# A change to a kernel

A Trainium2 kernel in Tile for eight cores. Each change is traced through the code before it is run; then its result is given, and at the end why.

## The inputs

From the reference program:

~~~python
kernel_name = 'mk_seq_postln_d1_jaxref_r2_eba977'
~~~

The reference program's inputs, by name, type and shape, before any split over the cores:

~~~text
L0_attn_query: bfloat16 [16, 1024, 512]
L0_attn_key_param: bfloat16 [1, 32, 512]
L0_attn_Wq: bfloat16 [512, 512]
L0_attn_bq: bfloat16 [512]
L0_attn_Wk: bfloat16 [512, 512]
L0_attn_bk: bfloat16 [512]
L0_attn_Wv: bfloat16 [512, 512]
L0_attn_bv: bfloat16 [512]
L0_attn_Wo: bfloat16 [512, 512]
L0_attn_bo: bfloat16 [512]
L0_ffn_Win: bfloat16 [512, 64]
L0_ffn_bin_: bfloat16 [64]
L0_ffn_W1: bfloat16 [64, 16]
L0_ffn_b1: bfloat16 [64, 16]
L0_ffn_W2: bfloat16 [64, 16]
L0_ffn_b2: bfloat16 [64]
L0_ffn_Wout: bfloat16 [64, 512]
L0_ffn_bout: bfloat16 [512]
~~~

## The kernel

This version passes the check below.

~~~python
from contextlib import ExitStack
import numpy as np
from concourse import mybir
from concourse.masks import make_identity
from concourse.replica_groups import get_cc_xor_peer_info
BF = mybir.dt.bfloat16
F32 = mybir.dt.float32
I32 = mybir.dt.int32
ALU = mybir.AluOpType
ACTF = mybir.ActivationFunctionType
AX = mybir.AxisListType
ET = mybir.EngineType
R = 8
G = 2
NT = 16
EPS = 1e-5
SCALE = 1.0 / np.sqrt(32.0)
def input_shard_spec():
    return {"L0_attn_query": (("core_a", "core_b", "hbm"), None, None)}
def kernel(tc, ins, outs):
    nc = tc.nc
    x = ins["L0_attn_query"].rearrange("b t d -> (b t) d")
    out = outs[0].rearrange("b t d -> (b t) d")
    GRP = [list(range(8))]
    W = lambda n: (ins[n][:, :] if len(ins[n].shape) == 2 else ins[n][:] if len(ins[n].shape) == 1 else ins[n])
    es = ExitStack()
    cp = es.enter_context(tc.sbuf_pool(name="const", bufs=1))
    dsts = [cp.tile([128, 7, G, 512], BF, name=f"d{r}") for r in range(R)]
    xs = cp.tile([128, NT, 512], BF, name="xs")
    xT = cp.tile([128, 4, 2048], BF, name="xT")
    ident = cp.tile([128, 128], BF, name="ident")
    make_identity(nc, ident[:])
    ones_bf = cp.tile([128, 128], BF, name="ones_bf")
    nc.vector.memset(ones_bf[:], 1.0)
    Wqk = cp.tile([128, 4, 512], BF, name="Wqk")
    crow = cp.tile([1, 512], BF, name="crow")
    Vbd = cp.tile([128, 16, 128], BF, name="Vbd")
    wo = cp.tile([128, 4, 512], BF, name="wo")
    W2c = cp.tile([128, 4, 66], BF, name="W2c")
    boW = cp.tile([1, 66], BF, name="boW")
    boB = cp.tile([128, 512], BF, name="boB")
    WinX = cp.tile([128, 4, 66], BF, name="WinX")
    Dm = cp.tile([128, 9, 65], BF, name="Dm")
    Tc = cp.tile([128, 8, 128], BF, name="Tc")
    Wx = cp.tile([65, 512], BF, name="Wx")
    binc = cp.tile([128, 1], F32, name="binc")
    cst = cp.tile([65, 1], F32, name="cst")
    epsc = cp.tile([128, 1], F32, name="epsc")
    nc.vector.memset(epsc[:], EPS)
    mask = cp.tile([128, 16, 9], F32, name="mask")
    t9 = [cp.tile([128, 16, 9], F32, name=f"t9{i}") for i in range(2)]
    for t in t9:
        nc.gpsimd.memset(t[:, :, 0:1], -1.0)
    nc.gpsimd.memset(mask[:], 1.0)
    nc.gpsimd.memset(mask[:, :, 0:1], 0.0)
    invk = cp.tile([128, 16, 8], F32, name="invk")
    for j in range(8):
        nc.gpsimd.memset(invk[:, :, j:j + 1], 1.0 / (j + 1))
    wp = es.enter_context(tc.sbuf_pool(name="work", bufs=2))
    pz = es.enter_context(tc.psum_pool(name="pz", bufs=2))
    pt = es.enter_context(tc.psum_pool(name="pt", bufs=1))
    py = es.enter_context(tc.psum_pool(name="py", bufs=3))
    BANK = {'pta': 0, 'po': 0, 'pst': 1, 'pg': 1, 'ps': 2, 'pf': 1}
    def bank(name, shape, dt=F32):
        return pt.tile(shape, dt, name=name, tag="b%d" % BANK[name])
    rot = [0]
    def pprep(shape, dt, name):
        rot[0] += 1
        return pt.tile(shape, dt, name=name, tag="b%d" % (rot[0] % 3 if rot[1:] == [] else 1 + rot[0] % 2))
    S = nc.scalar
    V = nc.vector
    T = nc.tensor
    P = nc.gpsimd
    fl = lambda t: t[:].rearrange("p a b -> p (a b)")
    scr = [dsts[r][:].rearrange("p a b c -> p (a b c)") for r in range(R)]
    def big(r, i, n=512):
        return scr[r][:, i * 512:i * 512 + 4 * n].rearrange("p (k n) -> p k n", k=4)
    wk, wq, wv = big(7, 0), big(7, 4), big(7, 8)
    wqT, woT = big(6, 0), big(6, 4)
    win = scr[6][:, 8 * 512:8 * 512 + 256].rearrange("p (k n) -> p k n", k=4)
    KTb = scr[6][:, 9 * 512:10 * 512].rearrange("p (k n) -> p k n", k=4)
    KT = scr[6][:, 10 * 512:11 * 512].rearrange("p (k j n) -> p k j n", k=4, j=4)
    woutb = scr[5][0:64, 0:512]
    kp = scr[5][0:32, 512:1024]
    brow = scr[5][0:16, 1024:1152]
    borow = scr[5][0:1, 1536:2048]
    bvrow = scr[5][0:1, 2048:2560]
    boutr = scr[5][0:1, 2560:3072]
    on512 = scr[5][:, 3072:3200]
    w1b, b1b, w2b = (scr[5][:, 3200 + 8 * i:3208 + 8 * i] for i in range(3))
    binb = scr[5][:, 3232:3233]
    b2b = scr[5][0:64, 3234:3235]
    S.activation(out=epsc[:, :], in_=epsc[:, :], func=ACTF.Sqrt)
    V.memset(epsc[:], EPS)
    nc.sync.dma_start(out=kp, in_=W("L0_attn_key_param")[0, :, :])
    nc.sync.dma_start(out=wk, in_=W("L0_attn_Wk").rearrange("(k p) n -> p k n", p=128))
    for i, n in enumerate(["bq", "bk", "bv", "bo"]):
        S.dma_start(out=brow[4 * i:4 * i + 4, :], in_=W(f"L0_attn_{n}").rearrange("(k p) -> k p", p=128))
    S.dma_start(out=borow, in_=W("L0_attn_bo").rearrange("(o n) -> o n", o=1))
    S.dma_start(out=bvrow, in_=W("L0_attn_bv").rearrange("(o n) -> o n", o=1))
    nc.sync.dma_start(out=wq, in_=W("L0_attn_Wq").rearrange("(k p) n -> p k n", p=128))
    xsb = xs[:].rearrange("p (h b) d -> p b h d", b=2)
    for hg in range(4):
        for b in range(2):
            o = b * 1024 + hg * 256
            nc.sync.dma_start(out=xsb[:, b, 2 * hg:2 * hg + 2, :], in_=x[o:o + 256, :].rearrange("(h p) d -> p h d", p=128))
    nc.sync.dma_start(out=wv, in_=W("L0_attn_Wv").rearrange("(k p) n -> p k n", p=128))
    nc.sync.dma_start(out=wo[:], in_=W("L0_attn_Wo").rearrange("(k p) n -> p k n", p=128))
    nc.sync.dma_start(out=win, in_=W("L0_ffn_Win").rearrange("(k p) n -> p k n", p=128))
    nc.sync.dma_start(out=woutb, in_=W("L0_ffn_Wout"))
    nc.sync.dma_start(out=boutr, in_=W("L0_ffn_bout").rearrange("(o n) -> o n", o=1))
    for hf in range(2):
        ps = slice(64 * hf, 64 * hf + 64)
        hs = slice(8 * hf, 8 * hf + 8)
        nc.sync.dma_start(out=w1b[ps, :], in_=W("L0_ffn_W1")[:, hs])
        nc.sync.dma_start(out=b1b[ps, :], in_=W("L0_ffn_b1")[:, hs])
        nc.sync.dma_start(out=w2b[ps, :], in_=W("L0_ffn_W2")[:, hs])
        nc.sync.dma_start(out=binb[ps, :], in_=W("L0_ffn_bin_").rearrange("(p o) -> p o", o=1))
    nc.sync.dma_start(out=b2b, in_=W("L0_ffn_b2").rearrange("(p o) -> p o", o=1))
    def pT(shape, dt=F32, name="pp"):
        return pprep(shape, dt, name)
    bcol = cp.tile([128, 4, 4], F32, name="bcol")
    bqb = cp.tile([128, 4], BF, name="bqb")
    kpT = cp.tile([128, 4, 32], BF, name="kpT")
    ktf = cp.tile([128, 4, 32], F32, name="ktf")
    V.memset(KTb, 0.0)
    P.memset(Vbd[:], 0.0)
    pk = pT([128, 4, 32], BF)
    for c in range(4):
        T.transpose(out=pk[:, c, :], in_=kp[:, c * 128:(c + 1) * 128], identity=ident[0:32, 0:32])
    V.tensor_copy(out=kpT[:], in_=pk[:])
    pb = pT([128, 16], BF)
    T.transpose(out=pb[:], in_=brow, identity=ident[0:16, 0:16])
    V.tensor_copy(out=fl(bcol), in_=pb[:])
    V.tensor_copy(out=bqb[:], in_=bcol[:, 0, :])
    pkt = pT([128, 4, 32])
    for k in range(4):
        for c in range(4):
            T.matmul(out=pkt[:, k, :], lhsT=wk[:, c, k * 128:(k + 1) * 128], rhs=kpT[:, c, :], start=(c == 0), stop=(c == 3))
    V.tensor_tensor(out=ktf[:], in0=pkt[:], in1=bcol[:, 1, :].unsqueeze(2).to_broadcast([128, 4, 32]), op=ALU.add)
    for h in range(4):
        q = slice(32 * h, 32 * h + 32)
        V.tensor_scalar(out=KTb[q, :, q], in0=ktf[q, :, :], scalar1=float(SCALE), scalar2=None, op0=ALU.mult)
    for k in range(4):
        pw = pprep([128, 512], BF, "pw")
        for c in range(4):
            T.transpose(out=pw[:, c * 128:(c + 1) * 128], in_=wq[:, c, k * 128:(k + 1) * 128], identity=ident[:])
        S.copy(out=wqT[:, k, :], in_=pw[:])
    for c in range(4):
        pq = pT([128, 512])
        for k in range(4):
            T.matmul(out=pq[:, k * 128:(k + 1) * 128], lhsT=wqT[:, k, c * 128:(c + 1) * 128], rhs=KTb[:, k, :], start=True, stop=True)
        S.copy(out=Wqk[:, c, :], in_=pq[:])
    pc = pT([1, 512])
    for k in range(4):
        T.matmul(out=pc[:, k * 128:(k + 1) * 128], lhsT=bqb[:, k:k + 1], rhs=KTb[:, k, :], start=True, stop=True)
    S.copy(out=crow[:], in_=pc[:])
    pbb = pT([128, 512])
    T.matmul(out=pbb[:], lhsT=ones_bf[0:1, :], rhs=borow, start=True, stop=True)
    S.copy(out=boB[:], in_=pbb[:])
    for h in range(NT):
        ptx = (pprep([128, 4, 128], BF, "ptx") if h % 2 else py.tile([128, 4, 128], BF, name="ptx2", tag="yp"))
        for c in range(4):
            T.transpose(out=ptx[:, c, :], in_=xs[:, h, c * 128:(c + 1) * 128], identity=ident[:])
        (S.copy if h % 3 == 2 else V.tensor_copy)(out=xT[:, :, h * 128:(h + 1) * 128], in_=ptx[:])
    def xbias(lo, hi):
        for h in range(lo, hi):
            P.tensor_tensor(out=xs[:, h, :], in0=xs[:, h, :], in1=boB[:], op=ALU.add)
    for j in range(4):
        P.tensor_copy(out=KT[:, :, j, :], in_=ktf[:])
    xbias(0, 6)
    def prep_v():
        pv = pT([128, 16, 32])
        for c in range(4):
            T.matmul(out=fl(pv), lhsT=KT[:, c, :, :].rearrange("p a b -> p (a b)"), rhs=wv[:, c, :], start=(c == 0), stop=False)
        T.matmul(out=fl(pv), lhsT=ones_bf[0:1, :], rhs=bvrow, start=False, stop=True)
        for j in range(4):
            q = slice(32 * j, 32 * j + 32)
            (S.copy if j % 2 else V.tensor_copy)(out=Vbd[q, :, q], in_=pv[q, :, :])
    def prep_wo():
        for c in range(4):
            pw = pprep([128, 512], BF, "pw")
            for k in range(4):
                T.transpose(out=pw[:, k * 128:(k + 1) * 128], in_=wo[:, k, c * 128:(c + 1) * 128], identity=ident[:])
            (S.copy if c % 2 else V.tensor_copy)(out=woT[:, c, :], in_=pw[:])
    def prep_win():
        V.memset(on512, 1.0 / 512)
        pm = pT([128, 64])
        for c in range(4):
            T.matmul(out=pm[:], lhsT=on512, rhs=win[:, c, :], start=(c == 0), stop=(c == 3))
        V.memset(WinX[:, :, 64:65], 1.0)
        V.memset(WinX[:, :, 65:66], 0.0)
        V.tensor_tensor(out=WinX[:, :, 0:64], in0=win, in1=pm[:].unsqueeze(1).to_broadcast([128, 4, 64]), op=ALU.subtract)
        p2 = pT([128, 4, 65])
        for k in range(4):
            for c in range(4):
                T.matmul(out=p2[:, k, :], lhsT=woT[:, c, k * 128:(k + 1) * 128], rhs=WinX[:, c, 0:65], start=(c == 0), stop=(c == 3))
        S.copy(out=W2c[:, :, 0:65], in_=p2[:])
        V.tensor_tensor(out=W2c[:, :, 65:66], in0=p2[:, :, 64:65], in1=W2c[:, :, 64:65], op=ALU.subtract)
        bob = cp.tile([128, 4], BF, name="bob")
        V.tensor_copy(out=bob[:], in_=bcol[:, 3, :])
        p3 = pT([1, 66])
        for c in range(4):
            T.matmul(out=p3[:], lhsT=bob[:, c:c + 1], rhs=WinX[:, c, :], start=(c == 0), stop=(c == 3))
        V.tensor_copy(out=boW[:], in_=p3[:])
        V.tensor_tensor(out=boW[:, 65:66], in0=p3[:, 64:65], in1=boW[:, 64:65], op=ALU.subtract)
    f8 = lambda name, n=8: cp.tile([128, n], F32, name=name)
    w1f, b1f, w2f, pos, sgn, aw, ws, th, ln, cw = (f8(n) for n in ("w1f", "b1f", "w2f", "pos", "sgn", "aw", "ws", "th", "ln", "cw"))
    aw2 = f8("aw2", 9)
    c0 = f8("c0", 1)
    id2 = cp.tile([128, 65], BF, name="id2")
    chl = cp.tile([128, 2], BF, name="chl")
    def prep_f1():
        P.tensor_copy(out=w1f[:], in_=w1b)
        P.tensor_copy(out=b1f[:], in_=b1b)
        P.tensor_copy(out=w2f[:], in_=w2b)
        P.tensor_copy(out=binc[:], in_=binb)
        P.tensor_scalar(out=pos[:], in0=w1f[:], scalar1=0.0, scalar2=None, op0=ALU.is_ge)
        P.tensor_scalar(out=sgn[:], in0=pos[:], scalar1=2.0, scalar2=-1.0, op0=ALU.mult, op1=ALU.add)
        P.tensor_tensor(out=aw[:], in0=w1f[:], in1=sgn[:], op=ALU.mult)
        P.tensor_scalar(out=aw[:], in0=aw[:], scalar1=1e-6, scalar2=None, op0=ALU.max)
        P.tensor_tensor(out=ws[:], in0=aw[:], in1=sgn[:], op=ALU.mult)
        P.tensor_tensor(out=aw2[:, 0:8], in0=aw[:], in1=w2f[:], op=ALU.mult)
        P.tensor_scalar(out=ln[:], in0=pos[:], scalar1=-1.0, scalar2=None, op0=ALU.add)
        P.tensor_tensor(out=ln[:], in0=ln[:], in1=aw2[:, 0:8], op=ALU.mult)
        P.tensor_tensor(out=cw[:], in0=w2f[:], in1=b1f[:], op=ALU.mult)
        P.tensor_tensor(out=cw[:], in0=cw[:], in1=pos[:], op=ALU.mult)
        P.memset(id2[:, 64:65], 0.0)
        P.tensor_tensor(out=id2[:, 0:64], in0=ident[:, 0:64], in1=ident[:, 64:128], op=ALU.add)
    def prep_f2():
        V.reciprocal(out=ws[:], in_=ws[:])
        V.tensor_reduce(out=aw2[:, 8:9], in_=ln[:], axis=AX.X, op=ALU.add)
        V.tensor_reduce(out=c0[:], in_=cw[:], axis=AX.X, op=ALU.add)
        V.scalar_tensor_tensor(out=th[:], in0=b1f[:], scalar=-1.0, in1=ws[:], op0=ALU.mult, op1=ALU.mult)
        S.copy(out=Tc[:], in_=th[:].unsqueeze(2).to_broadcast([128, 8, 128]))
        for h in range(9):
            P.tensor_scalar(out=Dm[:, h, :], in0=id2[:], scalar1=aw2[:, h:h + 1], scalar2=None, op0=ALU.mult)
        V.tensor_copy(out=chl[:, 0:1], in_=c0[:])
        V.tensor_tensor(out=chl[:, 1:2], in0=c0[:], in1=chl[:, 0:1], op=ALU.subtract)
        pcs = pT([64, 2])
        T.matmul(out=pcs[:], lhsT=id2[:, 0:64], rhs=chl[:], start=True, stop=True)
        V.memset(cst[64:65, :], 1.0)
        V.tensor_tensor(out=cst[0:64, :], in0=pcs[:, 0:1], in1=b2b, op=ALU.add)
        V.tensor_tensor(out=cst[0:64, :], in0=cst[0:64, :], in1=pcs[:, 1:2], op=ALU.add)
    def prep_f3():
        wsum = cp.tile([64, 1], F32, name="wsum")
        bsum = cp.tile([1, 1], F32, name="bsum")
        junkw = cp.tile([64, 512], BF, name="junkw")
        V.tensor_scalar(out=junkw[:], in0=woutb, scalar1=-1.0 / 512, scalar2=0.0, op0=ALU.mult, op1=ALU.add, accum_out=wsum[:])
        V.tensor_scalar(out=junkw[0:1, :], in0=boutr, scalar1=-1.0 / 512, scalar2=0.0, op0=ALU.mult, op1=ALU.add, accum_out=bsum[:])
        P.tensor_scalar(out=Wx[0:64, :], in0=woutb, scalar1=wsum[:], scalar2=None, op0=ALU.add)
        P.tensor_scalar(out=Wx[64:65, :], in0=boutr, scalar1=bsum[:], scalar2=None, op0=ALU.add)
    def newton(d):
        rl = wp.tile([128, 16, 32], F32, name="rl", bufs=1)
        ri = wp.tile([128, 16, 32], F32, name="ri", bufs=1)
        Sm = wp.tile([128, 16], F32, name="nS", bufs=1)
        C = wp.tile([128, 16], F32, name="nC", bufs=1)
        V.tensor_scalar(out=ri[:], in0=d[:], scalar1=0.0, scalar2=None, op0=ALU.is_gt)
        V.tensor_scalar(out=rl[:], in0=d[:], scalar1=0.0, scalar2=None, op0=ALU.max)
        V.tensor_reduce(out=C[:], in_=ri[:], axis=AX.X, op=ALU.add)
        V.tensor_reduce(out=Sm[:], in_=rl[:], axis=AX.X, op=ALU.add)
        V.reciprocal(out=C[:], in_=C[:])
        V.scalar_tensor_tensor(out=Sm[:], in0=Sm[:], scalar=-1.0, in1=C[:], op0=ALU.add, op1=ALU.mult)
        V.tensor_tensor(out=d[:], in0=d[:], in1=Sm[:].unsqueeze(2).to_broadcast([128, 16, 32]), op=ALU.subtract)
    fz = cp.tile([128, 32], F32, name="fz")
    V.memset(fz[:], 0.0)
    LIM = 16.001
    xTj = xT[:].rearrange("p c (n j) -> p c j n", j=16)
    U = [dict() for _ in range(NT)]
    H = [dict() for _ in range(NT)]
    ATs = {}
    def pe_z(n, jlo, jhi):
        k, jh = n // 2, n % 2
        if jlo == 0:
            U[n]["z"] = pz.tile([128, 16, 32], F32, name="zp", tag="z")
        zp = U[n]["z"]
        if jlo == 0:
            T.matmul(out=zp[:].rearrange("p (j h) s -> p j (h s)", j=8), lhsT=ones_bf[0:1, :], rhs=crow[:, k * 64:(k + 1) * 64].unsqueeze(1).to_broadcast([1, 8, 64]), start=True, stop=False)
        for j in range(jlo, jhi):
            for c in range(4):
                T.matmul(out=zp[:, 2 * j:2 * j + 2, :].rearrange("p a b -> p (a b)"), lhsT=xTj[:, c, 8 * jh + j, :], rhs=Wqk[:, c, k * 64:(k + 1) * 64], start=False, stop=(j == 7 and c == 3))
    def dve_max(n, lo, hi):
        for h in range(lo, hi):
            V.max(out=t9[n % 2][:, h, 1:9], in_=U[n]["z"][:, h, :])
    def dve_scan(n):
        cum = U[n]["cum"] = wp.tile([128, 16, 9], F32, name="cum")
        V.tensor_tensor_scan(out=fl(cum), data0=fl(mask), data1=fl(t9[n % 2]), initial=0.0, op0=ALU.mult, op1=ALU.add)
    def pool_mul(n):
        tq = U[n]["tq"] = wp.tile([128, 16, 8], F32, name="tq")
        P.tensor_tensor(out=tq[:], in0=U[n]["cum"][:, :, 1:9], in1=invk[:], op=ALU.mult)
    def dve_red(n):
        tau = U[n]["tau"] = wp.tile([128, 16], F32, name="tau")
        V.tensor_reduce(out=tau[:], in_=U[n]["tq"][:], axis=AX.X, op=ALU.max)
    def dve_d(n):
        d = U[n]["d"] = wp.tile([128, 16, 32], F32, name="d", bufs=4)
        V.tensor_tensor(out=d[:].rearrange("p (h j) s -> p j h s", h=2), in0=U[n]["z"][:].rearrange("p (j h) s -> p j h s", j=8), in1=U[n]["tau"][:].rearrange("p (j h) -> p j h", j=8).unsqueeze(3).to_broadcast([128, 8, 2, 32]), op=ALU.subtract)
    def act_relu(n):
        A = U[n]["A"] = wp.tile([128, 2, 8, 32], BF, name="A", bufs=4)
        U[n]["Av"] = A[:].rearrange("p h j s -> p (h j s)")
        U[n]["dv"] = fl(U[n]["d"])
        U[n]["T"] = wp.tile([128, 1], F32, name="T", bufs=4)
        S.activation(out=U[n]["Av"], in_=U[n]["dv"], func=ACTF.Relu, accum_out=U[n]["T"][:])
    def pool_bad(n):
        bad = U[n]["bad"] = wp.tile([128, 2], BF, name="bad")
        for i, k in enumerate((n, n - 1)):
            if 0 <= k < NT:
                P.tensor_scalar(out=bad[:, i:i + 1], in0=U[k]["T"][:], scalar1=LIM, scalar2=(256.0 if i else 1.0), op0=ALU.is_gt, op1=ALU.mult)
    def pe_flag(n):
        U[n]["pf"] = bank("pf", [1, 1])[:]
        ks = [i for i, k in enumerate((n, n - 1)) if 0 <= k < NT]
        for i in ks:
            T.matmul(out=U[n]["pf"], lhsT=ones_bf[:, 0:1], rhs=U[n]["bad"][:, i:i + 1], start=(i == ks[0]), stop=(i == ks[-1]))
    def act_fi(n):
        U[n]["fi"] = wp.tile([1, 1], I32, name="fi")
        S.copy(out=U[n]["fi"][:], in_=U[n]["pf"])
    def finish(d, Av, dv):
        for _ in range(2):
            newton(d)
        V.tensor_scalar(out=Av, in0=dv, scalar1=0.0, scalar2=0.0, op0=ALU.max, op1=ALU.add, accum_out=fz[:, 0:1])
        fy = wp.tile([128, 32], F32, name="fy", bufs=1)
        V.transpose(out=fy[:], in_=fz[:])
        fm = wp.tile([128, 1], F32, name="fm", bufs=1)
        V.tensor_reduce(out=fm[:], in_=fy[:], axis=AX.X, op=ALU.max)
        fq = wp.tile([1, 4], F32, name="fq", bufs=1)
        for b in range(4):
            V.tensor_copy(out=fq[:, b:b + 1], in_=fm[32 * b:32 * b + 1, :])
        f1 = wp.tile([1, 1], F32, name="f1", bufs=1)
        V.tensor_reduce(out=f1[:], in_=fq[:], axis=AX.X, op=ALU.max)
        fi2 = wp.tile([1, 1], I32, name="fi2", bufs=1)
        V.tensor_scalar(out=fi2[:], in0=f1[:], scalar1=LIM, scalar2=None, op0=ALU.is_gt)
        rv2 = V.value_load(fi2[0:1, 0:1], min_val=0, max_val=1)
        with tc.If(rv2 > 0, preferred_fallthrough_block=False):
            for _ in range(20):
                newton(d)
            V.tensor_scalar(out=Av, in0=dv, scalar1=0.0, scalar2=None, op0=ALU.max)
    def dve_if(n):
        rv = V.value_load(U[n]["fi"][0:1, 0:1], min_val=0, max_val=128 * 257)
        with tc.If(rv > 0):
            k = n
            if k < NT:
                newton(U[k]["d"])
                V.tensor_scalar(out=U[k]["Av"], in0=U[k]["dv"], scalar1=0.0, scalar2=0.0, op0=ALU.max, op1=ALU.add, accum_out=U[k]["T"][:])
            k = n - 1
            if k >= 0:
                with tc.If(rv > 255, preferred_fallthrough_block=False):
                    finish(U[k]["d"], U[k]["Av"], U[k]["dv"])
    def pe_AT(n):
        pta = U[n]["pta"] = bank("pta", [128, 2, 2, 128], BF)
        for h in range(2):
            for g in range(2):
                T.transpose(out=pta[:, h, g, :], in_=U[n]["A"][:, h, 4 * g:4 * g + 4, :].rearrange("p j s -> p (j s)"), identity=ident[:])
    def act_AT(n):
        k, jh = n // 2, n % 2
        if jh == 0:
            ATs[k] = wp.tile([128, 2, 4, 128], BF, name="AT", bufs=3)
        S.copy(out=ATs[k][:, :, 2 * jh:2 * jh + 2, :], in_=U[n]["pta"][:])
    def pe_OT(h):
        po = H[h]["po"] = bank("po", [128, 512])
        for jg in range(4):
            for g in range(2):
                T.matmul(out=po[:, jg * 128 + g * 64:jg * 128 + g * 64 + 64], lhsT=Vbd[:, 2 * (h // 2) + g, :], rhs=ATs[h // 2][:, g, jg, :].rearrange("p (n b l) -> p b n l", b=2, l=8)[:, h % 2], start=True, stop=True)
    def act_OT(h):
        OT = H[h]["OT"] = wp.tile([128, 4, 128], BF, name="OT")
        S.copy(out=fl(OT), in_=H[h]["po"][:])
    def pe_s(h):
        OT = H[h]["OT"]
        ps = H[h]["ps"] = bank("ps", [128, 66])[:]
        for c in range(4):
            T.matmul(out=ps, lhsT=xT[:, c, h * 128:(h + 1) * 128], rhs=WinX[:, c, :], start=(c == 0), stop=False)
        for c in range(4):
            T.matmul(out=ps, lhsT=OT[:, c, :], rhs=W2c[:, c, :], start=False, stop=False)
        T.matmul(out=ps, lhsT=ones_bf[0:1, :], rhs=boW[:], start=False, stop=True)
    def pe_y(h):
        OT = H[h]["OT"]
        yp = H[h]["yp"] = py.tile([128, 512], F32, name="yp", tag="yp")
        T.matmul(out=yp[:], lhsT=ident[:], rhs=xs[:, h, :], start=True, stop=False)
        for c in range(4):
            T.matmul(out=yp[:], lhsT=OT[:, c, :], rhs=wo[:, c, :], start=False, stop=(c == 3))
    def dve_nm(h):
        H[h]["nm"] = wp.tile([128, 1], F32, name="nm", bufs=6)
        sj = wp.tile([128, 2], F32, name="sj")
        V.tensor_scalar(out=sj[:], in0=H[h]["ps"][:, 64:66], scalar1=-1.0 / 512, scalar2=0.0, op0=ALU.mult, op1=ALU.add, accum_out=H[h]["nm"][:])
    def act_sq1(h):
        H[h]["q1"] = wp.tile([128, 1], F32, name="q1", bufs=4)
        junk = wp.tile([128, 512], BF, name="junk", bufs=1)
        S.activation(out=junk[:], in_=H[h]["yp"][:], func=ACTF.Square, bias=H[h]["nm"][:], accum_out=H[h]["q1"][:])
    def act_sqrt1(h):
        H[h]["stdc"] = wp.tile([128, 65], BF, name="stdc", bufs=4)
        S.activation(out=H[h]["stdc"][:], in_=H[h]["q1"][:].to_broadcast([128, 65]), func=ACTF.Sqrt, scale=1.0 / 512, bias=epsc[:])
    def dve_r1(h):
        H[h]["r1"] = wp.tile([128, 1], F32, name="r1", bufs=4)
        V.reciprocal(out=H[h]["r1"][:], in_=H[h]["stdc"][:, 0:1])
    def pool_e2(h):
        H[h]["e2"] = wp.tile([128, 1], F32, name="e2", bufs=5)
        P.tensor_scalar(out=H[h]["e2"][:], in0=H[h]["q1"][:], scalar1=EPS / 512, scalar2=EPS * EPS, op0=ALU.mult, op1=ALU.add)
    def act_sn(h):
        sn = H[h]["sn"] = wp.tile([128, 2, 64], BF, name="sn")
        sb = H[h]["ps"][:, 0:64].unsqueeze(1).to_broadcast([128, 2, 64])
        S.activation(out=sn[:], in_=sb, func=ACTF.Copy, scale=H[h]["r1"][:])
    def pe_sT(h):
        H[h]["pst"] = bank("pst", [128, 2, 128], BF)
        T.transpose(out=H[h]["pst"][:, 0, :], in_=H[h]["sn"][:].rearrange("p a b -> p (a b)"), identity=ident[:])
        T.transpose(out=H[h]["pst"][0:65, 1, :], in_=H[h]["stdc"][:], identity=ident[:])
    def act_sT(h):
        H[h]["sT"] = wp.tile([128, 128], BF, name="sT", bufs=3)
        S.activation(out=H[h]["sT"][:], in_=H[h]["pst"][:, 0, :], func=ACTF.Identity, bias=binc[:])
    def act_std(h):
        H[h]["stdB"] = wp.tile([65, 128], BF, name="stdB", bufs=3)
        S.copy(out=H[h]["stdB"][:], in_=H[h]["pst"][0:65, 1, :])
    def dve_u(h):
        u = H[h]["u"] = wp.tile([128, 8, 128], BF, name="u", bufs=2)
        V.tensor_tensor(out=u[:], in0=H[h]["sT"][:].unsqueeze(1).to_broadcast([128, 8, 128]), in1=Tc[:], op=ALU.max)
    def pe_g(h):
        pg = H[h]["pg"] = bank("pg", [65, 128])[:]
        T.matmul(out=pg, lhsT=Dm[:, 8, :], rhs=H[h]["sT"][:], start=True, stop=False)
        for i in range(8):
            T.matmul(out=pg, lhsT=Dm[:, i, :], rhs=H[h]["u"][:, i, :], start=False, stop=(i == 7))
    def dve_g(h):
        gT = H[h]["gT"] = wp.tile([65, 128], BF, name="gT")
        V.scalar_tensor_tensor(out=gT[:], in0=H[h]["pg"], scalar=cst[:], in1=H[h]["stdB"][:], op0=ALU.add, op1=ALU.mult)
    def pe_f(h):
        T.matmul(out=H[h]["yp"][:], lhsT=H[h]["gT"][:], rhs=Wx[:], start=False, stop=True, skip_group_check=True)
    def act_sq2(h):
        H[h]["q2"] = wp.tile([128, 1], F32, name="q2", bufs=4)
        junk = wp.tile([128, 512], BF, name="junk", bufs=1)
        S.activation(out=junk[:], in_=H[h]["yp"][:], func=ACTF.Square, bias=H[h]["nm"][:], accum_out=H[h]["q2"][:])
    def act_sqrt2(h):
        S.activation(out=H[h]["q2"][:], in_=H[h]["q2"][:], func=ACTF.Sqrt, scale=1.0 / 512, bias=H[h]["e2"][:])
    def dve_r2(h):
        H[h]["r2"] = wp.tile([128, 1], F32, name="r2", bufs=4)
        V.reciprocal(out=H[h]["r2"][:], in_=H[h]["q2"][:])
    def pool_nr(h):
        H[h]["nr"] = wp.tile([128, 1], F32, name="nr", bufs=4)
        P.tensor_tensor(out=H[h]["nr"][:], in0=H[h]["nm"][:], in1=H[h]["r2"][:], op=ALU.mult)
    def act_out(h):
        S.activation(out=xs[:, h, :], in_=H[h]["yp"][:], func=ACTF.Identity, scale=H[h]["r2"][:], bias=H[h]["nr"][:])
    def on(f, i, *a):
        if 0 <= i < NT:
            f(i, *a)
    U += [dict()]
    OPS = dict(scan=dve_scan, mul=pool_mul, red=dve_red, d=dve_d, relu=act_relu, bad=pool_bad, flag=pe_flag, fi=act_fi, AT=pe_AT, cAT=act_AT, OT=pe_OT, cOT=act_OT, s=pe_s, y=pe_y, sj=dve_nm, sq1=act_sq1, sqrt1=act_sqrt1, r1=dve_r1, e2=pool_e2, sn=act_sn, sT=pe_sT, csT=act_sT, cstd=act_std, u=dve_u, g=pe_g, gT=dve_g, f=pe_f, sq2=act_sq2, sqrt2=act_sqrt2, r2=dve_r2, nr=pool_nr, out=act_out)
    OPS["If"] = dve_if
    for i in range(4):
        OPS[f"z{i}"] = lambda n, i=i: pe_z(n, 2 * i, 2 * i + 2)
        OPS[f"m{i}"] = lambda n, i=i: dve_max(n, 4 * i, 4 * i + 4)
    ORDER = [('y', 7), ('cAT', 5), ('sqrt2', 9), ('sq1', 7), ('red', 2), ('OT', 6), ('sqrt1', 7), ('g', 8), ('d', 2), ('z1', 1), ('cOT', 6), ('relu', 2), ('e2', 8), ('If', 3), ('r2', 9), ('nr', 9), ('bad', 2), ('r1', 7), ('sn', 7), ('gT', 8), ('z2', 1), ('z3', 1), ('z0', 0), ('out', 9), ('AT', 4), ('m3', 1), ('sT', 7), ('m1', 1), ('m0', 1), ('m2', 1), ('scan', 1), ('csT', 7), ('cstd', 7), ('f', 8), ('sq2', 8), ('s', 6), ('sj', 6), ('flag', 2), ('fi', 2), ('mul', 1), ('u', 7)]
    LAST = max(q for _, q in ORDER)
    rot.append(1)
    with tc.manual_schedule(engines={ET.PE, ET.Activation, ET.DVE, ET.Pool}):
        for n in range(NT + 1 + LAST):
            for name, q in ORDER:
                k = n - q
                if 0 <= k < NT + (name in ("bad", "flag", "fi", "If")):
                    OPS[name](k)
            if n == 1:
                prep_f1()
                prep_v()
                xbias(6, NT)
            elif n == 2:
                prep_wo()
            elif n == 3:
                prep_win()
                prep_f2()
            elif n == 4:
                prep_f3()
    with tc.collective(replica_groups=GRP, sems=R, shared_outs=[d[:] for d in dsts]) as cc:
        for arm in tc.SwitchCoreId([ET.Pool], n=128):
            rank = arm.logical % 8
            for r in range(R):
                if rank == 0:
                    tot = 0
                    for s in range(1, 8):
                        tot += bin(get_cc_xor_peer_info(arm.logical + s, s, node_id_4=arm.node_id_4).peer_dma_mask).count("1")
                    cc.wait_entry_barrier(synchronizes=[])
                    cc.wait_inc(cc.sems[r], tot, acquire=[dsts[r][:]])
                else:
                    p = get_cc_xor_peer_info(arm.logical, rank, node_id_4=arm.node_id_4)
                    cc.remote_dma(dsts[r][:, rank - 1, :, :], xs[:, 2 * r:2 * r + 2, :], remote_sem=cc.sems[r], pid=p.peer_pid, routing_id=p.peer_routing_id, dma_engine_mask=p.peer_dma_mask)
    ov = out.rearrange("(s b h l) d -> s h l b d", s=8, b=2, l=128)
    for arm in tc.SwitchCoreId([ET.SP], n=128):
        if arm.logical % 8 != 0:
            continue
        for r in range(R):
            for s in range(8):
                src = xs[:, 2 * r:2 * r + 2, :] if s == 0 else dsts[r][:, s - 1, :, :]
                nc.sync.dma_start(out=ov[s, r], in_=src)
    es.close()
~~~

## The check

Each version is built for the chip and then run in the instruction-level simulator with its race detector on. The run must end, and the outputs must be finite and agree with the reference within bounds. A version can fail by a data race, a semaphore race, a deadlock, NaN or inf, wrong values, a read of memory that it has not written, or a refusal by the build. The simulator fills memory that was never written with NaN and refuses most reads of bytes that still belong to an earlier tile. Tile gives a tile its slot at its first write; tiles of one tag take their slots in the order in which the code first writes them, while other ready work may be reordered; a deadlock over slots is found when the kernel is built.

## Change 1, to the kernel above

~~~diff
--- before.py
+++ after.py
@@ -27,7 +27,7 @@
     cp = es.enter_context(tc.sbuf_pool(name="const", bufs=1))
     dsts = [cp.tile([128, 7, G, 512], BF, name=f"d{r}") for r in range(R)]
     xs = cp.tile([128, NT, 512], BF, name="xs")
-    xT = cp.tile([128, 4, 2048], BF, name="xT")
+    xT = cp.tile([128, 4, 16, 128], BF, name="xT")
     ident = cp.tile([128, 128], BF, name="ident")
     make_identity(nc, ident[:])
     ones_bf = cp.tile([128, 128], BF, name="ones_bf")
@@ -162,7 +162,7 @@
         ptx = (pprep([128, 4, 128], BF, "ptx") if h % 2 else py.tile([128, 4, 128], BF, name="ptx2", tag="yp"))
         for c in range(4):
             T.transpose(out=ptx[:, c, :], in_=xs[:, h, c * 128:(c + 1) * 128], identity=ident[:])
-        (S.copy if h % 3 == 2 else V.tensor_copy)(out=xT[:, :, h * 128:(h + 1) * 128], in_=ptx[:])
+        (S.copy if h % 3 == 2 else V.tensor_copy)(out=xT[:, :, :, h * 8:(h + 1) * 8].rearrange("p c j n -> p c n j"), in_=ptx[:].rearrange("p c (n j) -> p c n j", j=16))
     def xbias(lo, hi):
         for h in range(lo, hi):
             P.tensor_tensor(out=xs[:, h, :], in0=xs[:, h, :], in1=boB[:], op=ALU.add)
@@ -265,7 +265,6 @@
     fz = cp.tile([128, 32], F32, name="fz")
     V.memset(fz[:], 0.0)
     LIM = 16.001
-    xTj = xT[:].rearrange("p c (n j) -> p c j n", j=16)
     U = [dict() for _ in range(NT)]
     H = [dict() for _ in range(NT)]
     ATs = {}
@@ -278,7 +277,7 @@
             T.matmul(out=zp[:].rearrange("p (j h) s -> p j (h s)", j=8), lhsT=ones_bf[0:1, :], rhs=crow[:, k * 64:(k + 1) * 64].unsqueeze(1).to_broadcast([1, 8, 64]), start=True, stop=False)
         for j in range(jlo, jhi):
             for c in range(4):
-                T.matmul(out=zp[:, 2 * j:2 * j + 2, :].rearrange("p a b -> p (a b)"), lhsT=xTj[:, c, 8 * jh + j, :], rhs=Wqk[:, c, k * 64:(k + 1) * 64], start=False, stop=(j == 7 and c == 3))
+                T.matmul(out=zp[:, 2 * j:2 * j + 2, :].rearrange("p a b -> p (a b)"), lhsT=xT[:, c, 8 * jh + j, :], rhs=Wqk[:, c, k * 64:(k + 1) * 64], start=False, stop=(j == 7 and c == 3))
     def dve_max(n, lo, hi):
         for h in range(lo, hi):
             V.max(out=t9[n % 2][:, h, 1:9], in_=U[n]["z"][:, h, :])
@@ -366,7 +365,7 @@
         OT = H[h]["OT"]
         ps = H[h]["ps"] = bank("ps", [128, 66])[:]
         for c in range(4):
-            T.matmul(out=ps, lhsT=xT[:, c, h * 128:(h + 1) * 128], rhs=WinX[:, c, :], start=(c == 0), stop=False)
+            T.matmul(out=ps, lhsT=xT[:, c, :, h * 8:(h + 1) * 8].rearrange("p j n -> p n j"), rhs=WinX[:, c, :], start=(c == 0), stop=False)
         for c in range(4):
             T.matmul(out=ps, lhsT=OT[:, c, :], rhs=W2c[:, c, :], start=False, stop=False)
         T.matmul(out=ps, lhsT=ones_bf[0:1, :], rhs=boW[:], start=False, stop=True)
~~~

### Trace

1. The hunks, in order.
   - Hunk 1: `xT` becomes `[128, 4, 16, 128]` BF instead of `[128, 4, 2048]`; pool "const", one slot.
   - Hunk 2: the copy of each transposed block `ptx` into `xT` gets a permuted destination and a 4-D view of the PSUM source. It alternates between `S.copy` and `V.tensor_copy`.
   - Hunk 3: the view `xTj` is removed.
   - Hunk 4: `pe_z` takes `xT[:, c, 8 * jh + j, :]` as its stationary operand.
   - Hunk 5: `pe_s` takes `xT[:, c, :, h * 8:(h + 1) * 8]` rearranged to `p n j`.
   No semaphore, pool tag, bank or `ORDER` entry changes.

2. Space: 4 x 2048 x 2 = 16384 bytes per partition before, and 4 x 16 x 128 x 2 = 16384 after. There is no growth.

3. Index map of the old layout. Column `col = n*16 + j`, from `"p c (n j) -> p c j n", j=16`, so n runs 0..127 and j runs 0..15. Block h covers columns 128h..128h+127, so n = 8h..8h+7 with every j. Local column t of `ptx` has n = 8h + t//16 and j = t%16.

4. New write. The source `ptx[:]` is viewed `p c (n j) -> p c n j` with j=16, shape [128, 4, 8, 16], element (c, t//16, t%16). The destination slice is [128, 4, 16, 8], permuted to [128, 4, 8, 16].
   - h=0, t=17: n=1, j=1, stored at `xT[c, 1, 1]`.
   - h=7, t=40: local n=2, j=8, stored at `xT[c, 8, 58]`.
   - h=15, t=127: n=127, j=15, stored at `xT[c, 15, 127]`.
   These agree with the map in step 3.

5. Is every byte written before a read? For h=0..15 the slices 8h..8h+7 tile 0..127 exactly, for all c and all j. The 16 copies stand before the manual schedule, so Tile sees them as producers of each later read. Blocks h and h+1 interleave in 16-byte runs but share no element, so a Scalar copy beside a Vector copy overwrites nothing of the other's.

6. Operand legality of the copy. The destination has free steps 2048, 1, 128 with counts 4, 8, 16: a partition dimension and three free ones. The Trainium skill's SBUF page describes a 4-D tensor layout in which dim 0 gives the partitions and later dims are element steps inside the partition. The largest step, 2048, fits the 16-bit field, and the furthest element is 3*2048 + 15*128 + 127 = 8191, the last of the row. The PSUM side is only read, as bf16, at the same bytes as before. `dve_d` already uses a partition plus three free dims on this engine.

7. `pe_z` read. Old `xTj[:, c, 8*jh+j, :]` gave columns n*16 + (8jh+j) for n=0..127. New `xT[:, c, 8*jh+j, :]` gives the same tokens in the same n order, now contiguous. For n=0, j=0 it is row 0; for unit 15, jh=1, j=7 it is row 15, the last. `zp` rows keep their meaning, so `A`, `AT` and `OT` are undisturbed.

8. `pe_s` read. The slice is [128, 16, 8], and `p j n -> p n j` gives [128, 8, 16]. Flattened column t is n=t//16, j=t%16, token 128h+t: the same order as the old `h*128:(h+1)*128`. At h=15, t=127 it reads `xT[c, 15, 127]`. The 128 columns match the 128 partitions of `ps`, hence also `OT[:, c, :]` accumulated into the same rows.

9. Can the stationary operand carry two free dims? They are [1, 8] and [128, 16], so it cannot be flattened into one step. The passing lines use multi-dim moving operands, as in `ATs[...]` with `p b n l`, but flatten the stationary one (`KT ... "p a b -> p (a b)"`). The tensor engine page gives DoubleRow weights a 3-D access pattern, so the operand form holds several dims; it bounds the fast weight load's column step to 1,024 elements, and 128 lies inside. Whether the builder insists on a 2-D stationary operand is not printed; no shown line refuses it.

10. Stale names: `xTj` was used only in `pe_z`, which now names `xT`. The other uses of `xT` are `pe_s` and the write loop, both converted. No reader keeps the old three-dim indexing.

11. Ordering: instruction counts per engine and the `ORDER` list are unchanged, no write to `xT` occurs after the preparation, and accumulation flags in `zp` and `ps` are untouched. No wait leaves with the removed view, which emitted no instruction.

12. Weighing: the permutation agrees at all three sites, bytes and bounds hold, and no synchronisation moves. The riskiest new access is the stationary operand of `pe_s`; its rearranged [128, 8, 16] form, with 128 columns in old token order, closes the value question, leaving only a possible builder refusal. The forecast is a pass.

Verdict before the run: it passes the check (chance of passing: 84 in 100).

### Result

The version was refused by the build.

~~~text
AssertionError: matmul: the stationary operand (lhsT) lowers to [[8192, 128], [1, 8], [128, 16]], which must be a [K, M] pattern with exactly one free dimension (got 3 dims including the partition dim); slice or rearrange lhsT so its free dims merge (the compiler back end: "RHS AP can only have one free dimension")
~~~

## Trying a fix

The message allows a stationary operand one free dimension. Hunk 5 gives `pe_s` two: in `xT[:, c, :, h * 8:(h + 1) * 8]`, permuted to `p n j`, n steps 1 with count 8 and j steps 128 with count 16; [8192, 128] is the partition dimension. Merging needs the j count times its step, 16 * 128 = 2048, to equal the n step 1, or in the other order 8 * 1 to equal 128, so no rearrange helps. `pe_z` lowers to one run [1, 128] and is sound. The repair must supply `pe_s` with a token-ordered copy. By a rough tally of the tiles, another 16384 bytes in "const" would not fit, while `scr[0]` and `scr[1]` stand unused before the collective; 4 * 1024 = 4096 of their 7168 elements hold eight blocks each.

~~~diff
--- before.py
+++ after.py
@@ -77,4 +77,5 @@
         return scr[r][:, i * 512:i * 512 + 4 * n].rearrange("p (k n) -> p k n", k=4)
     wk, wq, wv = big(7, 0), big(7, 4), big(7, 8)
+    xTt = [big(r, 0, 1024) for r in range(2)]
     wqT, woT = big(6, 0), big(6, 4)
     win = scr[6][:, 8 * 512:8 * 512 + 256].rearrange("p (k n) -> p k n", k=4)
@@ -164,4 +165,5 @@
             T.transpose(out=ptx[:, c, :], in_=xs[:, h, c * 128:(c + 1) * 128], identity=ident[:])
         (S.copy if h % 3 == 2 else V.tensor_copy)(out=xT[:, :, :, h * 8:(h + 1) * 8].rearrange("p c j n -> p c n j"), in_=ptx[:].rearrange("p c (n j) -> p c n j", j=16))
+        (S.copy if h % 3 == 2 else V.tensor_copy)(out=xTt[h // 8][:, :, (h % 8) * 128:(h % 8 + 1) * 128], in_=ptx[:])
     def xbias(lo, hi):
         for h in range(lo, hi):
@@ -366,5 +368,5 @@
         ps = H[h]["ps"] = bank("ps", [128, 66])[:]
         for c in range(4):
-            T.matmul(out=ps, lhsT=xT[:, c, :, h * 8:(h + 1) * 8].rearrange("p j n -> p n j"), rhs=WinX[:, c, :], start=(c == 0), stop=False)
+            T.matmul(out=ps, lhsT=xTt[h // 8][:, c, (h % 8) * 128:(h % 8 + 1) * 128], rhs=WinX[:, c, :], start=(c == 0), stop=False)
         for c in range(4):
             T.matmul(out=ps, lhsT=OT[:, c, :], rhs=W2c[:, c, :], start=False, stop=False)
~~~

Each `pe_s` operand is now 128 adjacent elements in token order, and `pe_z` keeps its new layout. No tile is added. The new risk is that `pe_s` reads `dsts[0]` and `dsts[1]` until block 15, before peers write them; the collective must order those reads as it already orders those of `scr[6]` and `scr[7]`. The sixteen added copies use the same `ptx` slots, and Tile orders them. A pass is likely. Chance of passing: 86 in 100.

The patched version passed the check.

The run confirms that the one-run operand passes the build and the check, though not on a chip. The patch cures the fault. It gives up the single copy of the tokens: 16 copies are added, and `pe_s` reads `dsts[0]` up to block 7 and `dsts[1]` for blocks 8 to 15, so peers' writes to each can come only after its last `pe_s`. The text before the run named block 15 for both, which is right for `dsts[1]` alone. A small per-block tile filled from `xT` before `pe_s` was another place to mend.

## Why change 1 failed

The deciding rule is in the message: lhsT must be a [K, M] pattern with exactly one free dimension. Before the change both readers kept it. `xT[:, c, h * 128:(h + 1) * 128]` was one run, and `xTj[:, c, 8 * jh + j, :]` one dimension of step 16. A layout with each j contiguous keeps it for `pe_z` alone.

On a chip. The build refuses this version, so no program exists and nothing reaches a chip.

The trace in hindsight. Step 9 went wrong. It asked the right question and found that the dims "cannot be flattened into one step", then leaned on "The tensor engine page gives DoubleRow weights a 3-D access pattern, so the operand form holds several dims". That pattern is stated for `perf_mode=DoubleRow` on fp8 weights; it was assumed to cover a plain bf16 operand. The 1,024-element column step it also cited is a fast-weight-load condition on the step, and says nothing of two free dims.

The printed code pointed the other way. Every other stationary operand has one free dim, and `prep_v` flattens `KT[:, c, :, :].rearrange("p a b -> p (a b)")` explicitly, while moving operands such as `ATs[...]` stay multi-dimensional. Step 9 noted that contrast and drew nothing from it. Step 12 let the token order close only the value question and named a builder refusal as the one risk left, yet it still forecast a pass with nothing printed to set against that risk.

The index maps of steps 3, 4, 7 and 8 hold. Step 6's four-dim reasoning serves the copy engines only. The patched version keeps the permuted copy and the `pe_z` read, and the check passes them.

To carry over. When a tile's layout is permuted, work out the merged step and count pairs of each lhsT that reads it: a plain matmul's stationary operand must reduce to exactly one free dimension, even where the moving operand may keep several.
